# Rebalancing the first pairs of the convolution stage: tap copies moved between engines, PSUM banks reassigned for setup products and the second token mix, PE transposes for the values, and a reordered tail of the second layer norm

A Trainium2 kernel in raw Bass, reviewed for correctness before it was run.

## The reference

~~~python
import numpy as np
import jax
import jax.numpy as jnp
def _softmax(x, axis=-1):
    return jax.nn.softmax(x, axis=axis)
def _gelu(x):
    return jax.nn.gelu(x, approximate=True)
def _silu(x):
    return jax.nn.silu(x)
def _sigmoid(x):
    return jax.nn.sigmoid(x)
def _layernorm(x, axis=-1, eps=1e-05):
    m = jnp.mean(x, axis=axis, keepdims=True)
    v = jnp.var(x, axis=axis, keepdims=True)
    return (x - m) / jnp.sqrt(v + eps)
def _scatter_add(tgt, idx, src, axis=0):
    return tgt.at[idx].add(src)
def _segment_sum(src, seg, n):
    return jax.ops.segment_sum(src, seg, n)
kernel_name = 'mk_conv_attn_hybrid_d2_conv_nchw128_r4_a0959e'
def setup_inputs(seed: int=0):
    np.random.seed(seed)
    _w = jnp.asarray
    def _rec_inputs():
        import jax
        import jax.numpy as jnp
        _gk = jax.random.key(seed)
        x = -0.0002422 + 1 * jax.random.normal(jax.random.fold_in(_gk, 1), (32, 32, 16, 25), jnp.float32)
        return x
    x = _rec_inputs()
    def _L0_conv_setup():
        import jax, jax.numpy as jnp
        import numpy as np
        B, CIN, COUT, T, V = (32, 32, 32, 16, 25)
        CB = COUT // 4
        K = 5
        EPS = 1e-05
        def _bn(x, p):
            g, b, m, v = (p[0], p[1], p[2], p[3])
            s = g / jnp.sqrt(v + EPS)
            return x * s[None, :, None, None] + (b - m * s)[None, :, None, None]
        def _c1x1(x, W):
            return jnp.einsum('oc,bctv->botv', W, x)
        def _tconv(x, W, d):
            return jax.lax.conv_general_dilated(x, W[:, :, :, None], window_strides=(1, 1), padding=((2 * d, 2 * d), (0, 0)), rhs_dilation=(d, 1), dimension_numbers=('NCHW', 'OIHW', 'NCHW'))
        key = jax.random.key(seed)
        ks = iter(jax.random.split(key, 40))
        def adj(k):
            r = jax.random.uniform(k, (V, V))
            a = jnp.minimum(((r < 0.12) | (r.T < 0.12)).astype(jnp.float32) + jnp.eye(V, dtype=jnp.float32), 1.0)
            return a / jnp.maximum(a.sum(axis=1, keepdims=True), 1e-06)
        def bnp(k, c):
            k1, k2, k3, k4 = jax.random.split(k, 4)
            return jnp.stack([1.0 + 0.1 * jax.random.normal(k1, (c,)), 0.1 * jax.random.normal(k2, (c,)), 0.1 * jax.random.normal(k3, (c,)), jax.random.uniform(k4, (c,), minval=0.5, maxval=1.5)])
        def w(k, shape, fan_in):
            return jax.random.normal(k, shape) * (1.0 / np.sqrt(fan_in))
        inp = {'x': jax.random.normal(next(ks), (B, CIN, T, V), dtype=jnp.float32), 'A_learned': jax.random.normal(next(ks), (V, V), dtype=jnp.float32), 'A_flat': adj(next(ks)), 'A_intra': adj(next(ks)), 'A_inter': adj(next(ks)), 'Wgc': w(next(ks), (COUT, CIN), CIN), 'bn_gc': bnp(next(ks), COUT), 'Wb1': w(next(ks), (CB, COUT), COUT), 'bn_b1': bnp(next(ks), CB), 'Wt1': w(next(ks), (CB, CB, K), CB * K), 'bn_t1': bnp(next(ks), CB), 'Wb2': w(next(ks), (CB, COUT), COUT), 'bn_b2': bnp(next(ks), CB), 'Wt2': w(next(ks), (CB, CB, K), CB * K), 'bn_t2': bnp(next(ks), CB), 'Wb3': w(next(ks), (CB, COUT), COUT), 'bn_b3': bnp(next(ks), CB), 'bn_p3': bnp(next(ks), CB), 'Wb4': w(next(ks), (CB, COUT), COUT), 'bn_b4': bnp(next(ks), CB)}
        return inp
    _L0_conv_all = _L0_conv_setup()
    _L0_conv_in = {k: v for k, v in _L0_conv_all.items() if k in ('A_learned', 'A_flat', 'A_intra', 'A_inter', 'Wgc', 'bn_gc', 'Wb1', 'bn_b1', 'Wt1', 'bn_t1', 'Wb2', 'bn_b2', 'Wt2', 'bn_t2', 'Wb3', 'bn_b3', 'bn_p3', 'Wb4', 'bn_b4')}
    del _L0_conv_all
    def _L1_attn_setup():
        import jax, jax.numpy as jnp
        import numpy as np
        EMBED_DIM = 32
        GAMMA = 1.0
        B, S = (4, 1024)
        key = jax.random.key(seed)
        ks = jax.random.split(key, 6)
        return {'inputs': jax.random.normal(ks[0], (B, S, EMBED_DIM), dtype=jnp.float32), 'rotation_params': jax.random.normal(ks[1], (EMBED_DIM * EMBED_DIM,), dtype=jnp.float32), 'entangle_params': jax.random.normal(ks[2], (EMBED_DIM * EMBED_DIM,), dtype=jnp.float32), 'Wq': jax.random.normal(ks[3], (EMBED_DIM, EMBED_DIM), dtype=jnp.float32) / np.sqrt(EMBED_DIM), 'Wk': jax.random.normal(ks[4], (EMBED_DIM, EMBED_DIM), dtype=jnp.float32) / np.sqrt(EMBED_DIM), 'Wv': jax.random.normal(ks[5], (EMBED_DIM, EMBED_DIM), dtype=jnp.float32) / np.sqrt(EMBED_DIM)}
    _L1_attn_all = _L1_attn_setup()
    _L1_attn_in = {k: v for k, v in _L1_attn_all.items() if k in ('rotation_params', 'entangle_params', 'Wq', 'Wk', 'Wv')}
    del _L1_attn_all
    def _L1_ffn_setup():
        import jax, jax.numpy as jnp
        import numpy as np
        BN_EPS = 1e-05
        key = jax.random.key(seed)
        k1, k2, k3 = jax.random.split(key, 3)
        B, T, I, H = (16, 512, 32, 32)
        x = jax.random.normal(k1, (B, T, I), dtype=jnp.float32)
        W = jax.random.normal(k2, (H, I), dtype=jnp.float32) * (1.0 / np.sqrt(I))
        V = jnp.linalg.qr(jax.random.normal(k3, (H, H), dtype=jnp.float32))[0]
        gamma = jnp.ones((H,), dtype=jnp.float32)
        beta = jnp.zeros((H,), dtype=jnp.float32)
        return {'x': x, 'W': W, 'V': V, 'gamma': gamma, 'beta': beta}
    _L1_ffn_all = _L1_ffn_setup()
    _L1_ffn_in = {k: v for k, v in _L1_ffn_all.items() if k in ('W', 'V', 'gamma', 'beta')}
    del _L1_ffn_all
    return {'x': x, 'L0_conv_A_learned': _L0_conv_in['A_learned'], 'L0_conv_A_flat': _L0_conv_in['A_flat'], 'L0_conv_A_intra': _L0_conv_in['A_intra'], 'L0_conv_A_inter': _L0_conv_in['A_inter'], 'L0_conv_Wgc': _L0_conv_in['Wgc'], 'L0_conv_bn_gc': _L0_conv_in['bn_gc'], 'L0_conv_Wb1': _L0_conv_in['Wb1'], 'L0_conv_bn_b1': _L0_conv_in['bn_b1'], 'L0_conv_Wt1': _L0_conv_in['Wt1'], 'L0_conv_bn_t1': _L0_conv_in['bn_t1'], 'L0_conv_Wb2': _L0_conv_in['Wb2'], 'L0_conv_bn_b2': _L0_conv_in['bn_b2'], 'L0_conv_Wt2': _L0_conv_in['Wt2'], 'L0_conv_bn_t2': _L0_conv_in['bn_t2'], 'L0_conv_Wb3': _L0_conv_in['Wb3'], 'L0_conv_bn_b3': _L0_conv_in['bn_b3'], 'L0_conv_bn_p3': _L0_conv_in['bn_p3'], 'L0_conv_Wb4': _L0_conv_in['Wb4'], 'L0_conv_bn_b4': _L0_conv_in['bn_b4'], 'L1_attn_rotation_params': _L1_attn_in['rotation_params'], 'L1_attn_entangle_params': _L1_attn_in['entangle_params'], 'L1_attn_Wq': _L1_attn_in['Wq'], 'L1_attn_Wk': _L1_attn_in['Wk'], 'L1_attn_Wv': _L1_attn_in['Wv'], 'L1_ffn_W': _L1_ffn_in['W'], 'L1_ffn_V': _L1_ffn_in['V'], 'L1_ffn_gamma': _L1_ffn_in['gamma'], 'L1_ffn_beta': _L1_ffn_in['beta']}
def reference(x, L0_conv_A_learned, L0_conv_A_flat, L0_conv_A_intra, L0_conv_A_inter, L0_conv_Wgc, L0_conv_bn_gc, L0_conv_Wb1, L0_conv_bn_b1, L0_conv_Wt1, L0_conv_bn_t1, L0_conv_Wb2, L0_conv_bn_b2, L0_conv_Wt2, L0_conv_bn_t2, L0_conv_Wb3, L0_conv_bn_b3, L0_conv_bn_p3, L0_conv_Wb4, L0_conv_bn_b4, L1_attn_rotation_params, L1_attn_entangle_params, L1_attn_Wq, L1_attn_Wk, L1_attn_Wv, L1_ffn_W, L1_ffn_V, L1_ffn_gamma, L1_ffn_beta):
    import jax
    import jax.numpy as jnp
    def _L0_conv_ref(x, A_learned, A_flat, A_intra, A_inter, Wgc, bn_gc, Wb1, bn_b1, Wt1, bn_t1, Wb2, bn_b2, Wt2, bn_t2, Wb3, bn_b3, bn_p3, Wb4, bn_b4):
        import jax, jax.numpy as jnp
        import numpy as np
        B, CIN, COUT, T, V = (32, 32, 32, 16, 25)
        CB = COUT // 4
        K = 5
        EPS = 1e-05
        def _bn(x, p):
            g, b, m, v = (p[0], p[1], p[2], p[3])
            s = g / jnp.sqrt(v + EPS)
            return x * s[None, :, None, None] + (b - m * s)[None, :, None, None]
        def _c1x1(x, W):
            return jnp.einsum('oc,bctv->botv', W, x)
        def _tconv(x, W, d):
            return jax.lax.conv_general_dilated(x, W[:, :, :, None], window_strides=(1, 1), padding=((2 * d, 2 * d), (0, 0)), rhs_dilation=(d, 1), dimension_numbers=('NCHW', 'OIHW', 'NCHW'))
        res = x
        h = CIN // 2
        x = jnp.concatenate([x[:, :h], jnp.einsum('bctv,vw->bctw', x[:, h:], A_flat)], axis=1)
        x = jnp.concatenate([jnp.einsum('bctv,vw->bctw', x[:, :h], A_intra), jnp.einsum('bctv,vw->bctw', x[:, h:], A_inter)], axis=1)
        Al = jnp.abs(A_learned)
        d = jnp.maximum(Al.sum(axis=1), 1e-06) ** (-0.5)
        An = d[:, None] * Al * d[None, :]
        x_agg = jnp.einsum('bctv,vw->bctw', x, An)
        y = jax.nn.relu(_bn(_c1x1(x + x_agg, Wgc), bn_gc))
        b1 = _bn(_tconv(jax.nn.relu(_bn(_c1x1(y, Wb1), bn_b1)), Wt1, 1), bn_t1)
        b2 = _bn(_tconv(jax.nn.relu(_bn(_c1x1(y, Wb2), bn_b2)), Wt2, 2), bn_t2)
        p = jax.nn.relu(_bn(_c1x1(y, Wb3), bn_b3))
        p = jax.lax.reduce_window(p, -jnp.inf, jax.lax.max, (1, 1, 3, 1), (1, 1, 1, 1), ((0, 0), (0, 0), (1, 1), (0, 0)))
        b3 = _bn(p, bn_p3)
        b4 = _bn(_c1x1(y, Wb4), bn_b4)
        out = jnp.concatenate([b1, b2, b3, b4], axis=1)
        return jax.nn.relu(out + res)
    def _L1_attn_ref(inputs, rotation_params, entangle_params, Wq, Wk, Wv):
        import jax, jax.numpy as jnp
        import numpy as np
        EMBED_DIM = 32
        GAMMA = 1.0
        B, S = (4, 1024)
        D = EMBED_DIM
        rot = rotation_params.reshape(D, -1)
        ent = entangle_params.reshape(D, -1)
        rotated = jnp.einsum('bsd,de->bse', inputs, rot)
        entangled = jnp.einsum('bsd,de->bse', inputs, ent)
        Q = jnp.einsum('bsd,ed->bse', rotated, Wq)
        K = jnp.einsum('bsd,ed->bse', entangled, Wk)
        V = jnp.einsum('bsd,ed->bse', inputs, Wv)
        q2 = jnp.sum(Q * Q, axis=-1)
        k2 = jnp.sum(K * K, axis=-1)
        qk = jnp.einsum('bqd,bkd->bqk', Q, K)
        dist2 = q2[:, :, None] + k2[:, None, :] - 2.0 * qk
        scores = jnp.exp(-GAMMA * dist2)
        attn = jax.nn.softmax(scores, axis=-1)
        return jnp.einsum('bqk,bkd->bqd', attn, V)
    def _L1_ffn_ref(x, W, V, gamma, beta):
        import jax, jax.numpy as jnp
        import numpy as np
        BN_EPS = 1e-05
        B, T, H = (x.shape[0], x.shape[1], W.shape[0])
        Wx = jnp.einsum('bti,hi->bth', x, W)
        flat = Wx.reshape(B * T, H)
        mean = jnp.mean(flat, axis=0)
        var = jnp.var(flat, axis=0)
        Wx = ((flat - mean) * jax.lax.rsqrt(var + BN_EPS) * gamma + beta).reshape(B, T, H)
        Vt = V.T
        def step(yt, wx_t):
            yt = jax.nn.sigmoid(wx_t + yt @ Vt)
            return (yt, yt)
        y0 = jnp.zeros((B, H), dtype=Wx.dtype)
        _, ys = jax.lax.scan(step, y0, jnp.swapaxes(Wx, 0, 1))
        return jnp.swapaxes(ys, 0, 1)
    def _gn(v, G=32, eps=1e-05):
        B_, C_, H_, W_ = v.shape
        g = v.reshape(B_, G, C_ // G, H_, W_)
        m = jnp.mean(g, axis=(2, 3, 4), keepdims=True)
        s = jnp.var(g, axis=(2, 3, 4), keepdims=True)
        return ((g - m) / jnp.sqrt(s + eps)).reshape(v.shape)
    def _ln_c(v, eps=1e-06):
        m = jnp.mean(v, axis=1, keepdims=True)
        s = jnp.var(v, axis=1, keepdims=True)
        return (v - m) / jnp.sqrt(s + eps)
    def _ln_t(v, eps=1e-05):
        m = jnp.mean(v, axis=-1, keepdims=True)
        s = jnp.var(v, axis=-1, keepdims=True)
        return (v - m) / jnp.sqrt(s + eps)
    def _to_tokens(v):
        B_, C_, H_, W_ = v.shape
        return v.reshape(B_, C_, H_ * W_).transpose(0, 2, 1)
    def _from_tokens(t, like):
        B_, C_, H_, W_ = like.shape
        return t.transpose(0, 2, 1).reshape(B_, C_, H_, W_)
    x = _L0_conv_ref(x, L0_conv_A_learned, L0_conv_A_flat, L0_conv_A_intra, L0_conv_A_inter, L0_conv_Wgc, L0_conv_bn_gc, L0_conv_Wb1, L0_conv_bn_b1, L0_conv_Wt1, L0_conv_bn_t1, L0_conv_Wb2, L0_conv_bn_b2, L0_conv_Wt2, L0_conv_bn_t2, L0_conv_Wb3, L0_conv_bn_b3, L0_conv_bn_p3, L0_conv_Wb4, L0_conv_bn_b4)
    t = _to_tokens(x)
    t = t + _L1_attn_ref(_ln_t(t), L1_attn_rotation_params, L1_attn_entangle_params, L1_attn_Wq, L1_attn_Wk, L1_attn_Wv)
    t = t + _L1_ffn_ref(_ln_t(t), L1_ffn_W, L1_ffn_V, L1_ffn_gamma, L1_ffn_beta)
    x = _from_tokens(t, x)
    return x
_drawn_inputs = setup_inputs
def setup_inputs(seed=0):
    import zlib
    import numpy as np
    out = dict(_drawn_inputs(seed))
    spreads = {'L1_ffn_gamma': (1.0, 0.587), 'L1_ffn_beta': (0.0, 0.549)}
    factors = {}
    for name, (base, spread) in spreads.items():
        noise = np.random.default_rng([zlib.crc32(name.encode()), seed]).standard_normal(out[name].shape)
        drawn = base * np.exp(spread * noise) if base else spread * noise
        out[name] = jnp.asarray(drawn.astype(out[name].dtype))
    for name, factor in factors.items():
        out[name] = (out[name] * factor).astype(out[name].dtype)
    return out
~~~

## The kernel before

This version passed the check below.

Parts that the change does not touch are left out, as marked.

~~~python
from contextlib import ExitStack
import numpy as np
import concourse.bass as bass
from concourse import mybir
F32 = mybir.dt.float32
BF16 = mybir.dt.bfloat16
I32 = mybir.dt.int32
ALU = mybir.AluOpType
ACT = mybir.ActivationFunctionType
B, C, T, V = 32, 32, 16, 25
N = T * V
NB = 4
G = B // NB
PAIRS = G // 2
P = NB * C
BR, CB, K = 4, C // 4, 5
CH = C // 2
TT, MT = 4, 100
OUTER = (-2, -1, 1, 2)
PAD = 4 * V
EPS = 1e-5
L = 10
NC = N // L
PLACES = 8
ROOM = 4
SKIP = 2
FILL = 256
FILLS_FIRST = 6
COLS = G * NC
CHAINS = ((0, 3), (3, 6), (6, 8))
WIDE = 3 * NC
FULL = N // P
TAIL = N - FULL * P
TILES = NB * FULL + 1
UNITS = FULL + 1
PROB = TILES * N
RB = 8
EP = 3
TWO_ONES = float(np.frombuffer(np.uint32(0x3F803F80).tobytes(), np.float32)[0])
ARENA = 13300
MEET = (2.0 ** -18) ** 2
COLUMNS = {}
# ... lines 43 to 47 left out
LATE_W = _place(0, ("center", P), ("mean", P), ("wT", P), ("w", P), ("vT", P), ("avg4", P), ("tail_ones", P),
                ("mix", P), ("branch", P), ("taps", 2 * P), ("middle", P), ("rotT", P), ("wqT", P), ("entT", P),
                ("wkT", P), ("wvT", P), ("sel", C))
ALL_W = _place(LATE_W, ("al", MT), ("alT", MT), ("intraT", MT), ("interT", MT), ("flatT", MT), ("ident", P),
               ("bn_g", 3), ("bn_b", 3), ("bn_m", 3), ("bn_v", 3), ("keep", 3), ("pass", 3), ("not_first", 1),
               ("third", 1), ("gamma", 1), ("beta", 1), ("eps", 1), ("ones", C))
def build(nc, x_tok, x, consts, out):
    with ExitStack() as ctx:
        def sb(name, shape, dt=F32):
            return ctx.enter_context(nc.sbuf_tensor(name, shape, dt))
        def sem(name):
            return ctx.enter_context(nc.semaphore(name))
# ... lines 60 to 77 left out
        de = nc.dram_tensor("de", [PAIRS, P, N], BF16, kind="Internal").ap()
        scaled = nc.dram_tensor("scaled", [G, P, N], F32, kind="Internal").ap()
# ... lines 80 to 84 left out
        ps = ctx.enter_context(nc.psum_tensor("ps", [P, 8, 512], F32))
# ... lines 86 to 123 left out
        S_GC, S_Z, S_POST = 0, 1, 2
        plain_ready = sem("plain_ready")
        early_in, late_in, x_tok_in, x_in, e_out, sums_out, sums_in, out_done = (
            sem(n) for n in ("early_in", "late_in", "x_tok_in", "x_in", "e_out", "sums_out", "sums_in", "out_done"))
        e_in = [sem(f"e_in{i}") for i in range(PAIRS)]
        zeroed, abs_done, dve_c, act_c, pe_c, mlo_ready, prep_done, bn_ready, rows_ready, w2_made, w2_ready = (
            sem(n) for n in ("zeroed", "abs_done", "dve_c", "act_c", "pe_c", "mlo_ready", "prep_done", "bn_ready",
                             "rows_ready", "w2_made", "w2_ready"))
        (v_mixed, y0_ready, mixed, y_ready, branched, zp_ready, mx_ready, u_ready, u_act, pooled, tapped, ts_ready,
         t0_ready) = (
            sem(n) for n in ("v_mixed", "y0_ready", "mixed", "y_ready", "branched", "zp_ready", "mx_ready",
                             "u_ready", "u_act", "pooled", "tapped", "ts_ready", "t0_ready"))
        (centered, sq_ready, var_done, ln_ready, rstd_ready, xl_ready, kq_done, k1_ready, q1_ready,
         k_squared, q_copied, v_done, v_ready, vt_ready, e_done, es_ready, e_step, e_ready) = (
# ... lines 138 to 140 left out
        (s_done, st_done, e1_done, et_done, p_ready, pv_done, us_ready, spread_done, w2_done, rden_ready, nrm_ready, t1_ready) = (
            sem(n) for n in ("s_done", "st_done", "e1_done", "et_done", "p_ready", "pv_done", "us_ready", "spread_done", "w2_done",
                             "rden_ready", "nrm_ready", "t1_ready"))
        wc_done, wc_ready, centered2, cen_ready, sq2_ready, var2_done, ln2_ready, rs2_ready, wx_done, u2_ready, stat_ready = (
            sem(n) for n in ("wc_done", "wc_ready", "centered2", "cen_ready", "sq2_ready", "var2_done", "ln2_ready", "rs2_ready",
                             "wx_done", "u2_ready", "stat_ready"))
        log_ready = sem("log_ready")
        bn_c, bn_pe, bn_act, primed, cmp_c, cmp_pe, flag_ok, added = (
            sem(n) for n in ("bn_c", "bn_pe", "bn_act", "primed", "cmp_c", "cmp_pe", "flag_ok", "added"))
        start_ok = [sem(f"start_ok{h}") for h in range(len(CHAINS))]
        seeded = [sem(f"seeded{h}") for h in range(len(CHAINS))]
        pre = [sem(f"pre{h}") for h in range(len(CHAINS))]
        y_ok = [sem(f"y_ok{h}") for h in range(len(CHAINS))]
        E_LOADS = 2 * NB
        WARM_FIRST, WARM = 10, 2
        PRIMED = ROOM * WIDE
        PRIME_ORDER = (0, 2, 4, 1, 3, 5)
        FILL_BANK, SMALL_BANK = 6, 7
        LAST_STEP_ADDS = L - 1 + len(CHAINS)
        def by_step(t, s):
            return t[:, :, :].rearrange("p g (c s) -> p s (g c)", s=L)[:, bass.ds(s, 1), :].rearrange("p o n -> p (o n)")
        TAIL_BANK, PV_BANK, SUM_BANK, NORM_BANK = 4, 5, 6, 7
        LAST_W2, LAST_WX, LAST_NORM = {G - 2: 0, G - 1: 1}, {G - 3: 3, G - 2: 0, G - 1: 5}, {G - 2: 2, G - 1: 4}
        def place(sweep, s):
            return s - SKIP - 1 if sweep == 0 else s % PLACES
        def step_slot(h, p, steps=1):
            width = (CHAINS[h][1] - CHAINS[h][0]) * NC
            return ps[:, 2 * h + p // ROOM, width * (p % ROOM):width * (p % ROOM + steps)]
        def seed_count(sweep, s):
            return s // ROOM + (PLACES // ROOM + 1) * sweep if sweep else (s - SKIP - 1) // ROOM + 1
        def y_part(h, s):
            return yb[:, s, CHAINS[h][0]:CHAINS[h][1], :].rearrange("p g c -> p (g c)")
        def apart(eng):
            eng.wait_ge(early_in, 16)
        ACT_TAPS = (2, 3)
        def tap_input(par, j, k):
            o = PAD + V * OUTER[k] * (j + 1)
            return tap_in[par][j][C * k:C * k + C, :], zp[par][C * j:C * j + C, o:o + N]
        def at(t, g):
            return t[:, bass.ds(g, 1), :].rearrange("p o n -> p (o n)")
        block = ctx.enter_context(nc.Block())
        @block.sync
        def _(sp):
            sp.dma_start(cst[:, LATE_W:], consts[:, LATE_W:]).then_inc(early_in, 16)
            def load_tokens(i):
                sp.dma_start(xks[0:MT], x_tok[2 * i:2 * i + 2].rearrange("g p n -> p g n")).then_inc(x_tok_in, 16)
            def store_entropies(i):
                sp.wait_ge(e_ready, i + 1)
                sp.dma_start(de[i], ep[:, 2, :]).then_inc(e_out, 16)
            def spread_entropies(i, n):
                sp.wait_ge(e_out, 16 * (i + 1))
                dst = (ek, eq)[n]
                for b in range(NB):
                    sp.dma_start(
                        dst[C * b + EP * n:C * b + EP * n + EP, 2 * i:2 * i + 2, :],
                        de[i].rearrange("(g m r) n -> r g m n", g=2, m=2)[
                            RB * b:RB * b + EP, :, n, :]).then_inc(e_in[i], 16)
# ... lines 198 to 222 left out
            def store_output(sums):
                for h, (lo, hi) in enumerate(CHAINS):
                    sp.wait_ge(added, LAST_STEP_ADDS * (sums - 1) + L + h)
                    sp.dma_start(out[lo:hi].rearrange("g p n -> p g n"), outs[:, lo:hi, :]).then_inc(out_done, 16)
                sp.wait_ge(out_done, 16 * len(CHAINS) * sums)
            store_output(1)
            sp.wait_ge(flag_ok, 1)
# ... lines 230 to 232 left out
        def _(pool):
# ... lines 234 to 236 left out
            for n, (t, v) in enumerate(fills):
                if n:
                    pool.wait_ge(zeroed, n)
                nc.gpsimd.memset(t, v).then_inc(zeroed, 1)
            pool.wait_ge(zeroed, len(fills))
            pool.wait_ge(early_in, 16)
            def square_parts(i):
# ... lines 244 to 265 left out
        def _(act):
            nc.scalar.preload_act_table_set("natural_log_exp_and_others")
            act.wait_ge(early_in, 16)
            nc.scalar.activation(dd, c_("al", MT), ACT.Abs, accum_out=rowsum)
            nc.scalar.activation(t2, c_("alT", MT), ACT.Abs).then_inc(abs_done, 1)
            nc.scalar.activation(bn_ln, c_("bn_v"), ACT.Ln, bias=c_("eps")).then_inc(act_c, 1)
            act.wait_ge(act_c, 1)
# ... lines 273 to 280 left out
                    act.wait_ge(mixed, 2 * i + par + 1)
                    nc.scalar.activation(y4[par], ps[:, 2 * par + 1, 0:N], ACT.Relu, bias=bn_h2[:, S_GC:S_GC + 1],
                                         scale=bn_s2[:, S_GC:S_GC + 1]).then_inc(y_ready, 1)
            def z_part(par, lo, hi, f):
                return nc.scalar.activation(zp[par][lo:hi, PAD:PAD + N], ps[lo:hi, 2 * par, 0:N], f,
                                            bias=bn_h2[lo:hi, S_Z:S_Z + 1], scale=bn_s2[lo:hi, S_Z:S_Z + 1])
            def branches(i):
                for par in range(2):
                    act.wait_ge(branched, 2 * i + par + 1)
                    z_part(par, 0, 96, ACT.Relu).then_inc(zp_ready, 1)
                for par in range(2):
                    act.wait_ge(zp_ready, 2 * i + par + 1)
                    for k in ACT_TAPS:
                        last = nc.scalar.copy(*tap_input(par, 1, k))
                    last.then_inc(u_act, 1)
                    z_part(par, 96, P, ACT.Identity).then_inc(plain_ready, 1)
            def t_relu(i):
                for par in range(2):
                    g = 2 * i + par
                    act.wait_ge(ts_ready, g + 1)
                    nc.scalar.activation(at(t0, g), ts[par], ACT.Relu,
                                         bias=bn_h2[:, S_POST:S_POST + 1]).then_inc(t0_ready, 1)
            def squares(i):
                for par in range(2):
                    act.wait_ge(centered, 2 * i + par + 1)
# ... lines 306 to 314 left out
            def kq_copies(i):
                for par in range(2):
                    g = 2 * i + par
                    act.wait_ge(kq_done, g + 1)
                    for dst, s, n, ready in ((kf, sqk, 4, k1_ready), (qf, sqq, 5, q1_ready)):
                        nc.scalar.copy(dst[:, g, :], ps[:, n + 2 * par, 0:N])
                        nc.scalar.activation(s[par], ps[:, n + 2 * par, 0:N], ACT.Square).then_inc(ready, 1)
            def v_copy(g, bank):
                act.wait_ge(v_done, g + 1)
                nc.scalar.copy(vst[:, g, :, 0:C - 1],
                               ps[:, bank, 0:TILES * C].rearrange("p (t c) -> p t c", c=C)[:, :, 0:C - 1]).then_inc(
                                   v_ready, 1)
            def v_copies(i):
# ... lines 328 to 357 left out
            def inner(g, q):
                act.wait_ge(s_done, FULL * g + q + 1)
                nc.scalar.activation(prob[g % 2][:, NB * q:NB * q + NB, :], ps[:, 0:NB, 0:N], ACT.Exp,
                                     scale=2.0).then_inc(e1_done, 1)
# ... lines 362 to 365 left out
            def outer(g, q):
                act.wait_ge(e1_done, FULL * g + q + 1)
                p = prob[g % 2][:, NB * q:NB * q + NB, :]
                nc.scalar.activation(p, p, ACT.Exp).then_inc(p_ready, 1)
            def outer_tail(g):
                act.wait_ge(et_done, g + 1)
                p = prob[g % 2][:, TILES - 1, :]
                nc.scalar.activation(p, p, ACT.Exp).then_inc(p_ready, 1)
            def norm2(g, step):
                bank = LAST_NORM.get(g, NORM_BANK)
                if step == 0:
                    act.wait_ge(centered2, g + 1)
                    if g < G - 2:
                        act.wait_ge(var2_done, g)
                    nc.scalar.activation(squares_of.get(g, sq2), ps[:, bank, 0:N], ACT.Square).then_inc(sq2_ready, 1)
                elif step == 1:
                    act.wait_ge(var2_done, g + 1)
                    if 0 < g < G - 3:
                        act.wait_ge(u2_ready, g)
                    elif g == G - 2:
                        act.wait_ge(u2_ready, G - 3)
                    nc.scalar.activation(roots_of.get(g, rs2), ps[:, bank, 0:N], ACT.Ln, bias=c_("eps")).then_inc(ln2_ready, 1)
                else:
                    act.wait_ge(ln2_ready, g + 1)
                    nc.scalar.activation(roots_of.get(g, rs2), roots_of.get(g, rs2), ACT.Exp, scale=-0.5).then_inc(rs2_ready, 1)
# ... lines 391 to 396 left out
            def weights(g):
# ... lines 398 to 404 left out
                if g > 2:
                    norm2(g - 3, 1)
                    norm2(g - 3, 2)
                outer(g, 0)
                inner(g, 2)
# ... lines 410 to 414 left out
            outer(0, 0)
            kq_squares(PAIRS - 1)
            inner(0, 2)
            outer(0, 1)
            e_copies(PAIRS - 1)
            for g in range(1, G):
                weights(g)
            inner_tail(G - 1)
            outer(G - 1, 2)
            outer_tail(G - 1)
            last_reciprocals(G - 2)
            last_reciprocals(G - 1)
            for g in range(G - 3, G):
                norm2(g, 0)
            for g in range(G - 3, G):
                for step in range(1, 3):
                    norm2(g, step)
            act.wait_ge(bn_c, 3)
            nc.scalar.activation(lnv, nvar, ACT.Ln, bias=c_("eps"), scale=-1.0).then_inc(bn_act, 1)
            act.wait_ge(bn_act, 1)
            nc.scalar.activation(rsv, lnv, ACT.Exp, scale=-0.5).then_inc(bn_act, 1)
            nc.scalar.preload_act_table_set("sigmoid_and_others")
            def step(h, sweep, s):
                nc.scalar.activation(y_part(h, s + 1), step_slot(h, place(sweep, s)), ACT.Sigmoid).then_inc(y_ok[h], 1)
            def steps(base):
                for s in range(L):
                    for h in range(len(CHAINS)):
                        act.wait_ge(pre[h], base + s)
                        step(h, 1, s)
            act.wait_ge(bn_c, 6)
            for h, (lo, hi) in enumerate(CHAINS):
                nc.scalar.activation(y_part(h, SKIP + 1), ul[:, SKIP, lo:hi, :].rearrange("p g c -> p (g c)"),
                                     ACT.Sigmoid, bias=shf_first, scale=scl).then_inc(y_ok[h], 1)
            for s in range(SKIP + 1, L):
                for h in range(len(CHAINS)):
                    act.wait_ge(pre[h], s - SKIP)
                    step(h, 0, s)
            act.wait_ge(cmp_c, 1)
            steps(L - SKIP)
# ... lines 454 to 458 left out
        def _(dve):
# ... lines 460 to 467 left out
            dve.wait_ge(act_c, 4)
            link(nc.vector.tensor_scalar(dd, c_("ident", MT)[:, 0:MT], dcol, None, ALU.mult))
            link(nc.vector.tensor_tensor(bn_s, bn_r, c_("bn_g"), ALU.mult))
            link(nc.vector.tensor_tensor(bn_ms, bn_s, c_("bn_m"), ALU.mult))
            link(nc.vector.tensor_tensor(bn_h, c_("bn_b"), bn_ms, ALU.subtract))
            dve.wait_ge(pe_c, 1)
            link(nc.vector.scalar_tensor_tensor(out=ia, in0=ps[0:MT, 2, 0:MT], scalar=dcol,
                                                in1=c_("ident", MT)[:, 0:MT], op0=ALU.mult, op1=ALU.add))
            link(nc.vector.tensor_tensor(bn_h2, bn_h, c_("keep"), ALU.mult))
            link(nc.vector.tensor_tensor(bn_s, bn_s, c_("keep"), ALU.mult))
            link(nc.vector.tensor_tensor(bn_s2, bn_s, c_("pass"), ALU.add))
            dve.sem_inc(bn_ready, 1)
            dve.wait_ge(pe_c, 3)
            nc.vector.tensor_copy(mlo[:, 0, :], ps[0:MT, 2, 0:MT])
            link(nc.vector.tensor_copy(t2, ps[0:MT, 3, 0:MT]))
            dve.wait_ge(pe_c, 4)
            nc.vector.tensor_copy(mlo[:, 1, :], ps[0:MT, 0, 0:MT]).then_inc(mlo_ready, 1)
            dve.wait_ge(zeroed, 4)
            def y_copy(i):
                for par in range(2):
                    dve.wait_ge(v_mixed, 2 * i + par + 1)
                    nc.vector.tensor_copy(y0[par], ps[:, 2 * par, 0:N]).then_inc(y0_ready, 1)
            def tap_inputs(i):
                for par in range(2):
                    g = 2 * i + par
                    z = zp[par]
                    dve.wait_ge(zp_ready, g + 1)
                    nc.vector.tensor_tensor(mx[par][64:96, :], z[64:96, PAD - V:PAD - V + N],
                                            z[64:96, PAD + V:PAD + V + N], ALU.max).then_inc(mx_ready, 1)
                    for j in range(2):
                        for k in range(len(OUTER)):
                            if j == 0 or k not in ACT_TAPS:
                                last = nc.vector.tensor_copy(*tap_input(par, j, k))
                        last.then_inc(u_ready, 1)
                    dve.wait_ge(mx_ready, g + 1)
                    mid = z[64:96, PAD:PAD + N]
                    nc.vector.tensor_tensor(mid, mid, mx[par][64:96, :], ALU.max).then_inc(pooled, 1)
            def add_x(i):
                for par in range(2):
                    dve.wait_ge(tapped, 2 * i + par + 1)
                    nc.vector.scalar_tensor_tensor(out=ts[par], in0=ps[:, 2 * par + 1, 0:N],
                                                   scalar=bn_s2[:, S_POST:S_POST + 1], in1=at(t0, 2 * i + par),
                                                   op0=ALU.mult, op1=ALU.add).then_inc(ts_ready, 1)
            def norm(i):
                for par in range(2):
                    g = 2 * i + par
                    dve.wait_ge(rstd_ready, g + 1)
                    nc.vector.tensor_tensor(xl[par], ps[:, 4 + 2 * par, 0:N], rstd[par],
                                            ALU.mult).then_inc(xl_ready, 1)
            y_copy(0)
            dve.wait_ge(pe_c, 6)
            nc.vector.tensor_copy(aq[:, 0, :], ps[:, 6, 0:P])
            nc.vector.tensor_copy(aq[:, 1, :], ps[:, 7, 0:P]).then_inc(prep_done, 1)
            tap_inputs(0)
            dve.wait_ge(wc_done, 1)
            nc.vector.tensor_copy(wc[:, :], ps[:, 5, 0:P]).then_inc(wc_ready, 1)
            dve.wait_ge(x_in, 16)
            add_x(0)
            nc.vector.tensor_copy(
                last_row[:, :].rearrange("p (b c) -> p b c", b=NB),
                c_("ident").rearrange("p (b c) -> p b c", b=NB)[:, :, C - 1:C].to_broadcast([P, NB, C])).then_inc(
                    rows_ready, 1)
            dve.wait_ge(rows_ready, 1)
            nc.vector.tensor_tensor(rest[:, :], c_("ident"), last_row[:, :], ALU.subtract).then_inc(rows_ready, 1)
            for i in range(PAIRS - 1):
                y_copy(i + 1)
                norm(i)
                tap_inputs(i + 1)
                add_x(i + 1)
            norm(PAIRS - 1)
            for par in range(2):
                dve.wait_ge(kq_done, G - 1 + par)
                nc.vector.tensor_copy(qf[:, G - 2 + par, :], ps[:, 5 + 2 * par, 0:N]).then_inc(q_copied, 1)
                dve.wait_ge(k_squared, par + 1)
                nc.vector.tensor_copy(kf[:, G - 2 + par, :], ps[:, 4 + 2 * par, 0:N]).then_inc(k1_ready, 1)
            for par in range(2):
                dve.wait_ge(v_done, G - 1 + par)
                nc.vector.tensor_copy(vst[:, G - 2 + par, :, 0:C - 1],
# ... lines 546 to 567 left out
            def quotient(g):
                bank = LAST_W2.get(g, SUM_BANK)
                dve.wait_ge(w2_done, g + 1)
                dve.wait_ge(rden_ready, g + 1)
                if g > 0:
                    dve.wait_ge(t1_ready, g)
                nc.vector.tensor_tensor(nrm, ps[:, bank, 0:N], rden, ALU.mult).then_inc(nrm_ready, 1)
            def residual(g):
                dve.wait_ge(nrm_ready, g + 1)
                nc.vector.tensor_tensor(at(t0, g), at(t0, g), nrm, ALU.add).then_inc(t1_ready, 1)
            def project2(g):
                bank = LAST_WX.get(g, NORM_BANK)
                dve.wait_ge(wx_done, g + 1)
                dve.wait_ge(rs2_ready, g + 1)
                nc.vector.tensor_tensor(ul[:, :, g, :],
                                        ps[:, bank, 0:N].rearrange("p (c s) -> p s c", s=L),
                                        roots_of.get(g, rs2).rearrange("p (c s) -> p s c", s=L), ALU.mult).then_inc(u2_ready, 1)
            def stats(g):
# ... lines 586 to 633 left out
            FIRST = ((SKIP + 1, SKIP + 1 + ROOM), (SKIP + 1 + ROOM, L))
            LATER = ((0, ROOM), (ROOM, 2 * ROOM))
# ... lines 636 to 651 left out
            def add_residual(base, seeding=False):
                for j in range(L - 1):
                    if seeding and j == ROOM:
                        last_seeds(base)
                    for h in range(len(CHAINS)):
                        dve.wait_ge(y_ok[h], base + j + 1)
                    nc.vector.tensor_tensor(by_step(outs, j), by_step(t0, j),
# ... lines 659 to 675 left out
            with dve.If(dve.value_load(flag[0:1, 0:1], min_val=0, max_val=1) != 0):
                with dve.Fori(0, NC - 1) as k:
                    for h in range(len(CHAINS)):
                        chain(h, 2 * L - SKIP + L * k)
                        for lo, hi in LATER:
                            seed(h, 1, lo, hi)
                    last_seeds(2 * L - SKIP + L * k)
                for h in range(len(CHAINS)):
                    dve.wait_ge(y_ok[h], 2 * L - SKIP + L * (NC - 1))
                dve.wait_ge(out_done, 16 * len(CHAINS))
                add_residual(2 * L - SKIP + L * (NC - 2))
        @block.tensor
        def _(pe):
            mm_ = nc.tensor.matmul
            def warm():
                mm_(ps[0:PAD, 4, 0:PAD], zp[0][:, 0:PAD], zp[0][:, 0:PAD], start=True, stop=True)
# ... lines 692 to 694 left out
            pe.wait_ge(dve_c, 2)
            mm_(ps[0:MT, 2, 0:MT], t2, dd, start=True, stop=True).then_inc(pe_c, 1)
            for _ in range(WARM):
                warm()
            pe.wait_ge(dve_c, 6)
            mm_(ps[0:MT, 2, 0:MT], c_("intraT", MT), ia, start=True, stop=True).then_inc(pe_c, 1)
            mm_(ps[0:MT, 3, 0:MT], c_("interT", MT), ia, start=True, stop=True).then_inc(pe_c, 1)
            for _ in range(WARM):
                warm()
            pe.wait_ge(dve_c, 10)
            mm_(ps[0:MT, 0, 0:MT], c_("flatT", MT), t2, start=True, stop=True).then_inc(pe_c, 1)
            for _ in range(WARM):
                warm()
            pe.wait_ge(mlo_ready, 1)
            def mix_v(i):
                pe.wait_ge(x_tok_in, 16 * i + 16)
                for par in range(2):
                    if i > 0:
                        pe.wait_ge(plain_ready, 2 * i + par - 1)
                    if i > 1:
                        pe.wait_ge(v_ready, 2 * i + par - 3)
                    for tt in range(TT):
                        for h in range(2):
                            o = P * tt + NB * CH * h
                            last = mm_(ps[NB * CH * h:NB * CH * (h + 1), 2 * par, MT * tt:MT * tt + MT],
                                       xk[par][0:MT, o:o + NB * CH], mlo[:, h, :], start=True, stop=True,
                                       skip_group_check=True)
                    last.then_inc(v_mixed, 1)
            def mix_c(i):
                for par in range(2):
                    pe.wait_ge(y0_ready, 2 * i + par + 1)
                    if i > 0:
                        pe.wait_ge(ts_ready, 2 * i + par - 1)
                    mm_(ps[:, 2 * par + 1, 0:N], c_("mix"), y0[par], start=True, stop=True).then_inc(mixed, 1)
            def branches(i):
                for par in range(2):
                    pe.wait_ge(y_ready, 2 * i + par + 1)
                    mm_(ps[:, 2 * par, 0:N], c_("branch"), y4[par], start=True, stop=True).then_inc(branched, 1)
            def taps(i, pars=(0, 1)):
                for par in pars:
                    o = COLUMNS["taps"][0]
                    for j in range(2):
                        pe.wait_ge(u_ready, 2 * (2 * i + par) + j + 1)
                        if j:
                            pe.wait_ge(u_act, 2 * i + par + 1)
                        mm_(ps[:, 2 * par + 1, 0:N], cst[:, o + P * j:o + P * j + P], tap_in[par][j],
                            start=(j == 0), stop=False)
                    pe.wait_ge(pooled, 2 * i + par + 1)
                    pe.wait_ge(plain_ready, 2 * i + par + 1)
                    mm_(ps[:, 2 * par + 1, 0:N], c_("middle"), zp[par][:, PAD:PAD + N],
                        start=False, stop=True).then_inc(tapped, 1)
            def center(i):
                for par in range(2):
                    g = 2 * i + par
                    pe.wait_ge(t0_ready, g + 1)
                    if i > 0:
                        pe.wait_ge(k1_ready, g - 1)
                    mm_(ps[:, 4 + 2 * par, 0:N], c_("center"), at(t0, g), start=True, stop=True).then_inc(centered, 1)
            def variance(i):
                for par in range(2):
                    g = 2 * i + par
                    pe.wait_ge(sq_ready, g + 1)
                    if i > 0:
                        pe.wait_ge(es_ready, g - 1)
                    mm_(ps[:, 5 + 2 * par, 0:N], c_("mean"), sq[par], start=True, stop=True).then_inc(var_done, 1)
            def project_kq(i):
                for par in range(2):
                    pe.wait_ge(xl_ready, 2 * i + par + 1)
                    mm_(ps[:, 4 + 2 * par, 0:N], aq[:, 1, :], xl[par], start=True, stop=True)
                    mm_(ps[:, 5 + 2 * par, 0:N], aq[:, 0, :], xl[par], start=True, stop=True).then_inc(kq_done, 1)
            def value_products(g, bank):
                for k in range(FULL):
                    mm_(ps[:, bank, P * k:P * k + P], xl[g % 2][:, P * k:P * k + P], c_("ident"),
                        start=True, stop=True, skip_group_check=True)
                for b in range(NB):
                    last = mm_(ps[C * b:C * b + C, bank, P * FULL:P * FULL + C], xl[g % 2][:, N - C:N],
                               c_("ident")[:, C * b:C * b + C], start=True, stop=True, skip_group_check=True)
                last.then_inc(v_done, 1)
            def values_early(i, par):
                pe.wait_ge(plain_ready, 2 * (i + 1) + par + 1)
                value_products(2 * i + par, 2 * par)
            def entropies(i):
                pe.wait_ge(q1_ready, 2 * i + 2)
                for par in range(2):
                    for n, s in enumerate((sqk, sqq)):
                        o = 2 * C * par + C * n
                        last = mm_(ps[o:o + C, 5 + 2 * par, 0:N], c_("sel"), s[par], start=True, stop=True,
                                   skip_group_check=True)
                    last.then_inc(e_done, 1)
            def project_v(i):
                for par in range(2):
                    g = 2 * i + par
                    pe.wait_ge(k1_ready, g + 1)
                    value_products(g, 4 + 2 * par)
                    pe.wait_ge(q1_ready, g + 1)
                    for n, s in enumerate((sqk, sqq)):
                        o = 2 * C * par + C * n
                        last = mm_(ps[o:o + C, 5 + 2 * par, 0:N], c_("sel"), s[par], start=True, stop=True,
                                   skip_group_check=True)
                    last.then_inc(e_done, 1)
            mix_v(0)
            pe.wait_ge(late_in, 16)
            mix_c(0)
            mm_(ps[:, 6, 0:P], c_("rotT"), c_("wqT"), start=True, stop=True).then_inc(pe_c, 1)
            mm_(ps[:, 7, 0:P], c_("entT"), c_("wkT"), start=True, stop=True).then_inc(pe_c, 1)
            mm_(ps[:, 5, 0:P], c_("center"), c_("wT"), start=True, stop=True).then_inc(wc_done, 1)
            branches(0)
            pe.wait_ge(prep_done, 1)
            taps(0)
            for i in range(PAIRS - 1):
                mix_v(i + 1)
                center(i)
                mix_c(i + 1)
                variance(i)
                branches(i + 1)
                project_kq(i)
                for par in range(2):
                    values_early(i, par)
                    taps(i + 1, (par,))
                entropies(i)
            def scores(g, q):
                if q == 0:
                    pe.wait_ge(k1_ready, g + 1)
                    pe.wait_ge(q1_ready, g + 1)
                    pe.wait_ge(e_in[g // 2], 16 * E_LOADS)
                if FULL * g + q:
                    pe.wait_ge(e1_done, FULL * g + q)
                for b in range(NB):
                    mm_(ps[:, b, 0:N], kf[C * b:C * b + C, g, P * q:P * q + P], qf[C * b:C * b + C, g, :],
                        start=True, stop=False)
                for b in range(NB):
                    r = slice(C * b, C * b + 2 * EP)
                    last = mm_(ps[:, b, 0:N], ek[r, g, P * q:P * q + P], eq[r, g, :], start=False, stop=True)
                last.then_inc(s_done, 1)
            def tail_scores(g):
                if g > 0:
                    pe.wait_ge(et_done, g)
                for b in range(NB):
                    o = slice(C * b, C * b + C)
                    mm_(ps[o, TAIL_BANK, 0:N], kf[o, g, N - C:N], qf[o, g, :], start=True, stop=False,
                        skip_group_check=True)
                for b in range(NB):
                    r = slice(C * b, C * b + 2 * EP)
                    last = mm_(ps[C * b:C * b + C, TAIL_BANK, 0:N], ek[r, g, N - C:N], eq[r, g, :], start=False,
                               stop=True, skip_group_check=True)
                last.then_inc(st_done, 1)
            def products(g, k):
                if k == 0 and g > 0:
                    pe.wait_ge(us_ready, g)
                pe.wait_ge(p_ready, UNITS * g + k + 1)
                for b in range(NB):
                    mm_(ps[C * b:C * b + C, PV_BANK, 0:N], vst[:, g, NB * k + b, :], prob[g % 2][:, NB * k + b, :],
                        start=(k == 0), stop=False, skip_group_check=True)
            def tail_products(g):
                pe.wait_ge(vt_ready, g + 1)
                pe.wait_ge(p_ready, UNITS * (g + 1))
                mm_(ps[:, PV_BANK, 0:N], vt[:, g, :], prob[g % 2][:, TILES - 1, :], start=False, stop=True,
                    skip_group_check=True).then_inc(pv_done, 1)
            def spread_sums(g):
                pe.wait_ge(us_ready, g + 1)
# ... lines 855 to 866 left out
            def center2(g):
                bank = LAST_NORM.get(g, NORM_BANK)
                pe.wait_ge(t1_ready, g + 1)
                if g > 0 and bank == NORM_BANK:
                    pe.wait_ge(u2_ready, g)
                mm_(ps[:, bank, 0:N], c_("center"), t0[:, g, :], start=True, stop=True).then_inc(centered2, 1)
            def variance2(g):
                bank = LAST_NORM.get(g, NORM_BANK)
                pe.wait_ge(sq2_ready, g + 1)
                mm_(ps[:, bank, 0:N], c_("mean"), squares_of.get(g, sq2), start=True, stop=True).then_inc(var2_done, 1)
            def project2(g):
                bank = LAST_WX.get(g, NORM_BANK)
                if bank == NORM_BANK:
                    pe.wait_ge(ln2_ready, g + 1)
                elif g == G - 2:
                    pe.wait_ge(nrm_ready, G - 1)
                mm_(ps[:, bank, 0:N], wc[:, :], t0[:, g, :], start=True, stop=True).then_inc(wx_done, 1)
            center(PAIRS - 1)
            scores(0, 0)
# ... lines 886 to 896 left out
            products(0, 0)
            pe.wait_ge(wc_ready, 1)
            for g in range(1, G):
                scores(g, 1)
# ... lines 901 to 933 left out
            project2(G - 1)
            def prime(bank):
                mm_(ps[:, bank, 0:PRIMED], ek[:, 0, 0:P], ek[:, 0:2, :].rearrange("p b n -> p (b n)")[:, 0:PRIMED],
                    start=True, stop=True).then_inc(primed, 1)
# ... lines 938 to 944 left out
            for _ in range(FILLS_FIRST):
                fill()
            def step(h, sweep, s):
                mm_(step_slot(h, place(sweep, s)), c_("vT"), y_part(h, s), start=False, stop=True,
                    skip_group_check=True).then_inc(pre[h], 1)
            def steps(sweep):
                for s in range(L):
# ... lines 952 to 976 left out
def _constants(i):
# ... lines 978 to 989 left out
    bn[:, :, 0] = np.tile(i["L0_conv_bn_gc"], (1, NB))
    for j, name in enumerate(("bn_b1", "bn_b2", "bn_b3", "bn_b4")):
        bn[:, C * j:C * j + C, 1] = np.tile(i["L0_conv_" + name], (1, NB))
# ... lines 993 to 1004 left out
    put("gamma", np.tile(i["L1_ffn_gamma"], NB)[:, None])
    put("beta", np.tile(i["L1_ffn_beta"], NB)[:, None])
# ... lines 1007 to 1041 left out
    put("avg4", np.tile(np.eye(C, dtype=f) / NB, (NB, NB)))
    return m
def kernel(**inputs):
# ... lines 1045 to 1052 left out
    args = [nc.dram_tensor(k, a.shape, F32, kind="ExternalInput").ap() for k, a in arrays.items()]
    out = nc.dram_tensor("out", (G, P, N), F32, kind="ExternalOutput").ap()
# ... lines 1055 to 1058 left out
~~~

## The change

The change shortens the start of the pipeline. In the first pair the Scalar engine takes most of the second stack of tap copies. The three setup products share bank 4, so the second pair's token mix can run early into the idle banks 5 and 7. The value tiles are turned with PE transposes instead of full matmuls against the identity. At the end of attention, group G-3 finishes its second normalisation before the Scalar engine takes up the squares of the last group.

~~~diff
--- before.py
+++ after.py
@@ -172,8 +172,13 @@
             return yb[:, s, CHAINS[h][0]:CHAINS[h][1], :].rearrange("p g c -> p (g c)")
         def apart(eng):
             eng.wait_ge(early_in, 16)
         ACT_TAPS = (2, 3)
+        FIRST_ACT_TAPS = ((1, 2, 3), (0, 1, 2, 3))
+        def act_taps(i, par):
+            return FIRST_ACT_TAPS[par] if i == 0 else ACT_TAPS
+        def mixed_bank(i, par):
+            return 5 + 2 * par if i == 1 else 2 * par
         def tap_input(par, j, k):
             o = PAD + V * OUTER[k] * (j + 1)
             return tap_in[par][j][C * k:C * k + C, :], zp[par][C * j:C * j + C, o:o + N]
         def at(t, g):
@@ -289,9 +294,9 @@
                     act.wait_ge(branched, 2 * i + par + 1)
                     z_part(par, 0, 96, ACT.Relu).then_inc(zp_ready, 1)
                 for par in range(2):
                     act.wait_ge(zp_ready, 2 * i + par + 1)
-                    for k in ACT_TAPS:
+                    for k in act_taps(i, par):
                         last = nc.scalar.copy(*tap_input(par, 1, k))
                     last.then_inc(u_act, 1)
                     z_part(par, 96, P, ACT.Identity).then_inc(plain_ready, 1)
             def t_relu(i):
@@ -423,11 +428,14 @@
             outer(G - 1, 2)
             outer_tail(G - 1)
             last_reciprocals(G - 2)
             last_reciprocals(G - 1)
-            for g in range(G - 3, G):
-                norm2(g, 0)
-            for g in range(G - 3, G):
+            norm2(G - 3, 0)
+            norm2(G - 2, 0)
+            for step in range(1, 3):
+                norm2(G - 3, step)
+            norm2(G - 1, 0)
+            for g in range(G - 2, G):
                 for step in range(1, 3):
                     norm2(g, step)
             act.wait_ge(bn_c, 3)
             nc.scalar.activation(lnv, nvar, ACT.Ln, bias=c_("eps"), scale=-1.0).then_inc(bn_act, 1)
@@ -485,21 +493,23 @@
             dve.wait_ge(zeroed, 4)
             def y_copy(i):
                 for par in range(2):
                     dve.wait_ge(v_mixed, 2 * i + par + 1)
-                    nc.vector.tensor_copy(y0[par], ps[:, 2 * par, 0:N]).then_inc(y0_ready, 1)
+                    nc.vector.tensor_copy(y0[par], ps[:, mixed_bank(i, par), 0:N]).then_inc(y0_ready, 1)
             def tap_inputs(i):
                 for par in range(2):
                     g = 2 * i + par
                     z = zp[par]
                     dve.wait_ge(zp_ready, g + 1)
                     nc.vector.tensor_tensor(mx[par][64:96, :], z[64:96, PAD - V:PAD - V + N],
                                             z[64:96, PAD + V:PAD + V + N], ALU.max).then_inc(mx_ready, 1)
-                    for j in range(2):
-                        for k in range(len(OUTER)):
-                            if j == 0 or k not in ACT_TAPS:
-                                last = nc.vector.tensor_copy(*tap_input(par, j, k))
-                        last.then_inc(u_ready, 1)
+                    mine = [[tap_input(par, j, k) for k in range(len(OUTER)) if j == 0 or k not in act_taps(i, par)]
+                            for j in range(2)]
+                    for stack in mine:
+                        for dst, src in stack:
+                            last = nc.vector.tensor_copy(dst, src)
+                        if stack:
+                            last.then_inc(u_ready, 1 if mine[1] else 2)
                     dve.wait_ge(mx_ready, g + 1)
                     mid = z[64:96, PAD:PAD + N]
                     nc.vector.tensor_tensor(mid, mid, mx[par][64:96, :], ALU.max).then_inc(pooled, 1)
             def add_x(i):
@@ -515,23 +525,25 @@
                     nc.vector.tensor_tensor(xl[par], ps[:, 4 + 2 * par, 0:N], rstd[par],
                                             ALU.mult).then_inc(xl_ready, 1)
             y_copy(0)
             dve.wait_ge(pe_c, 6)
-            nc.vector.tensor_copy(aq[:, 0, :], ps[:, 6, 0:P])
-            nc.vector.tensor_copy(aq[:, 1, :], ps[:, 7, 0:P]).then_inc(prep_done, 1)
+            dve.wait_ge(wc_done, 1)
+            nc.vector.tensor_copy(aq[:, 0, :], ps[:, 4, 0:P])
+            nc.vector.tensor_copy(aq[:, 1, :], ps[:, 4, P:2 * P]).then_inc(prep_done, 1)
+            nc.vector.tensor_copy(wc[:, :], ps[:, 4, 2 * P:3 * P]).then_inc(wc_ready, 1)
             tap_inputs(0)
-            dve.wait_ge(wc_done, 1)
-            nc.vector.tensor_copy(wc[:, :], ps[:, 5, 0:P]).then_inc(wc_ready, 1)
             dve.wait_ge(x_in, 16)
             add_x(0)
+            y_copy(1)
             nc.vector.tensor_copy(
                 last_row[:, :].rearrange("p (b c) -> p b c", b=NB),
                 c_("ident").rearrange("p (b c) -> p b c", b=NB)[:, :, C - 1:C].to_broadcast([P, NB, C])).then_inc(
                     rows_ready, 1)
             dve.wait_ge(rows_ready, 1)
             nc.vector.tensor_tensor(rest[:, :], c_("ident"), last_row[:, :], ALU.subtract).then_inc(rows_ready, 1)
             for i in range(PAIRS - 1):
-                y_copy(i + 1)
+                if i:
+                    y_copy(i + 1)
                 norm(i)
                 tap_inputs(i + 1)
                 add_x(i + 1)
             norm(PAIRS - 1)
@@ -708,16 +720,16 @@
             pe.wait_ge(mlo_ready, 1)
             def mix_v(i):
                 pe.wait_ge(x_tok_in, 16 * i + 16)
                 for par in range(2):
-                    if i > 0:
+                    if i > 1:
                         pe.wait_ge(plain_ready, 2 * i + par - 1)
                     if i > 1:
                         pe.wait_ge(v_ready, 2 * i + par - 3)
                     for tt in range(TT):
                         for h in range(2):
                             o = P * tt + NB * CH * h
-                            last = mm_(ps[NB * CH * h:NB * CH * (h + 1), 2 * par, MT * tt:MT * tt + MT],
+                            last = mm_(ps[NB * CH * h:NB * CH * (h + 1), mixed_bank(i, par), MT * tt:MT * tt + MT],
                                        xk[par][0:MT, o:o + NB * CH], mlo[:, h, :], start=True, stop=True,
                                        skip_group_check=True)
                     last.then_inc(v_mixed, 1)
             def mix_c(i):
@@ -728,8 +740,10 @@
                     mm_(ps[:, 2 * par + 1, 0:N], c_("mix"), y0[par], start=True, stop=True).then_inc(mixed, 1)
             def branches(i):
                 for par in range(2):
                     pe.wait_ge(y_ready, 2 * i + par + 1)
+                    if i == 1:
+                        pe.wait_ge(plain_ready, par + 1)
                     mm_(ps[:, 2 * par, 0:N], c_("branch"), y4[par], start=True, stop=True).then_inc(branched, 1)
             def taps(i, pars=(0, 1)):
                 for par in pars:
                     o = COLUMNS["taps"][0]
@@ -748,28 +762,32 @@
                     g = 2 * i + par
                     pe.wait_ge(t0_ready, g + 1)
                     if i > 0:
                         pe.wait_ge(k1_ready, g - 1)
+                    else:
+                        pe.wait_ge(wc_ready, 1)
                     mm_(ps[:, 4 + 2 * par, 0:N], c_("center"), at(t0, g), start=True, stop=True).then_inc(centered, 1)
             def variance(i):
                 for par in range(2):
                     g = 2 * i + par
                     pe.wait_ge(sq_ready, g + 1)
                     if i > 0:
                         pe.wait_ge(es_ready, g - 1)
+                    else:
+                        pe.wait_ge(y0_ready, 2 + par + 1)
                     mm_(ps[:, 5 + 2 * par, 0:N], c_("mean"), sq[par], start=True, stop=True).then_inc(var_done, 1)
             def project_kq(i):
                 for par in range(2):
                     pe.wait_ge(xl_ready, 2 * i + par + 1)
                     mm_(ps[:, 4 + 2 * par, 0:N], aq[:, 1, :], xl[par], start=True, stop=True)
                     mm_(ps[:, 5 + 2 * par, 0:N], aq[:, 0, :], xl[par], start=True, stop=True).then_inc(kq_done, 1)
             def value_products(g, bank):
                 for k in range(FULL):
-                    mm_(ps[:, bank, P * k:P * k + P], xl[g % 2][:, P * k:P * k + P], c_("ident"),
-                        start=True, stop=True, skip_group_check=True)
+                    nc.tensor.transpose(ps[:, bank, P * k:P * k + P], xl[g % 2][:, P * k:P * k + P], c_("ident"))
                 for b in range(NB):
-                    last = mm_(ps[C * b:C * b + C, bank, P * FULL:P * FULL + C], xl[g % 2][:, N - C:N],
-                               c_("ident")[:, C * b:C * b + C], start=True, stop=True, skip_group_check=True)
+                    o = slice(C * b, C * b + C)
+                    last = mm_(ps[o, bank, P * FULL:P * FULL + C], xl[g % 2][:, N - C:N],
+                               c_("ident")[:, o], start=True, stop=True, skip_group_check=True)
                 last.then_inc(v_done, 1)
             def values_early(i, par):
                 pe.wait_ge(plain_ready, 2 * (i + 1) + par + 1)
                 value_products(2 * i + par, 2 * par)
@@ -794,16 +812,21 @@
                     last.then_inc(e_done, 1)
             mix_v(0)
             pe.wait_ge(late_in, 16)
             mix_c(0)
-            mm_(ps[:, 6, 0:P], c_("rotT"), c_("wqT"), start=True, stop=True).then_inc(pe_c, 1)
-            mm_(ps[:, 7, 0:P], c_("entT"), c_("wkT"), start=True, stop=True).then_inc(pe_c, 1)
-            mm_(ps[:, 5, 0:P], c_("center"), c_("wT"), start=True, stop=True).then_inc(wc_done, 1)
+            mm_(ps[:, 4, 2 * P:3 * P], c_("center"), c_("wT"), start=True, stop=True,
+                skip_group_check=True).then_inc(wc_done, 1)
+            mm_(ps[:, 4, 0:P], c_("rotT"), c_("wqT"), start=True, stop=True,
+                skip_group_check=True).then_inc(pe_c, 1)
+            mm_(ps[:, 4, P:2 * P], c_("entT"), c_("wkT"), start=True, stop=True,
+                skip_group_check=True).then_inc(pe_c, 1)
             branches(0)
+            mix_v(1)
             pe.wait_ge(prep_done, 1)
             taps(0)
             for i in range(PAIRS - 1):
-                mix_v(i + 1)
+                if i:
+                    mix_v(i + 1)
                 center(i)
                 mix_c(i + 1)
                 variance(i)
                 branches(i + 1)
~~~

## The check

The check is the build for the chip, then a run in the instruction-level simulator with its race detector on. The run must end, and the outputs must be finite and agree with the reference within bounds. The ways it can end:

A. it passes
B. a data race: two accesses to the same memory (SBUF, PSUM or DRAM) that nothing orders, a PSUM bank conflict among them
C. a semaphore race: a wait that different increments can meet, or an increment or clear that is not ordered with a wait and can change what the wait sees
D. deadlock or hang: instructions wait on each other for ever, whether the build finds the cycle, the simulator stops, or the run times out
E. NaN or inf turns up in an output or on the way
F. wrong values: finite, but they differ from the reference by more than the check allows
G. a read of memory that was never written or still holds another tile's data, or an access out of bounds
H. the build refuses the kernel: no space, an operand or instruction that the hardware rules do not allow, or a check of the builder such as low-precision accumulation
I. the chip stops the program with an error

## The review, before the run

**Tap copies and `u_ready`.**
- For i=0, par 0, ScalarE copies k=1,2,3 and VectorE's `mine[1]` holds k=0. `u_ready` goes 1, 2.
- For par 1, `mine[1]` is empty, so the last j=0 copy adds 2 and the count goes from 2 to 4. PE waits for 3 and 4, and both are met after the j=0 stack.
- From i=1 on, each par adds two single increments again (5, 6, ...).
- PE waits `u_act` at `2*i+par+1` before the j=1 product. ScalarE increments it once per par, after its last copy.
- At i=1 VectorE rewrites rows that ScalarE wrote at i=0. The chain is `u_act`, PE, `tapped`, then the wait in `add_x(0)`.
- ScalarE now reads the left pads of `zp`. The zero fill reaches it through `dve.wait_ge(zeroed, 4)`, `y0_ready` and `mixed`. The right pads already depended on that path.
- The increment of 2 on a compute instruction is the only one visible; everything else uses 1. The count is right, and the remaining question is whether the builder accepts it.

**Bank 4.**
- `warm()` wrote it earlier, on PE itself.
- The three products fill columns 0:128, 128:256 and 256:384. Each is a complete start/stop matmul, so a later `start` clears only written-bits and no data (the Trainium skill's PSUM page).
- VectorE waits `pe_c` 6 and `wc_done` 1 before reading. `pe_c` still reaches 4 in the setup and 6 here.
- The slices match: rot to `aq[:, 0]`, ent to `aq[:, 1]`, center·wT to `wc`.
- The next writer, `center(0)`, waits `wc_ready`, which follows the last of the three reads. Bank 6 is now unused before it.

**Banks 5 and 7, `mix_v(1)`.**
- The old setup products have left both banks, so no wait is needed before the write.
- All 128 partitions and columns 0:400 are written. `y_copy(1)` waits `v_mixed` 3 and 4, and reads through the same `mixed_bank`.
- `variance(0)` overwrites them after `y0_ready` 3 and 4.
- As far as `mix_c(0)`'s read goes, `y0` may be rewritten because PE ran `mix_c(0)` before `mix_v(1)`.

**Banks 0 and 2.** The `plain_ready` wait dropped from `mix_v(1)` returns in `branches(1)` as `par + 1`, the same value. For i=2, `mix_v` still waits `plain_ready` 3+par and `v_ready` 1+par.

**Banks 1 and 3.** `mix_c(1)` still waits `ts_ready` 1 and 2.

**Deadlock.**
- `mix_v(1)` now precedes `taps(0)` and needs `x_tok_in` at 32. The SP code for that load is not shown. Reusing the token buffer needs only `v_mixed` 2, which `mix_v(0)` supplies.
- VectorE's `y_copy(1)` follows `add_x(0)`, which needs `taps(0)`. PE does not need `y_copy(1)` until `mix_c(1)`. No cycle.

**Transposes.**
- `xl` was multiplied with `aq` and the float32 `ident`, and `sb` defaults to F32, so float32 in and float32 PSUM out agree.
- `in.T @ identity` is the same product as before, on 128×128 blocks.
- The four tail matmuls still write columns 384:416. The last of them increments `v_done`, after the transposes on the in-order engine.
- The transposes pass no `skip_group_check`, but the earlier groups in the banks are closed.

**Tail of `norm2`.**
- `sq2_ready` still counts groups 5, 6, 7; `ln2_ready` and `rs2_ready` keep the same order.
- Step 1 of group 5 needs `var2_done` 6, which comes from `variance2(5)` on `sq2_ready` 6. It does not need group 7's squares.
- Moving group 7's square later needs no buffer that was not already separate: the old order would have raced if group 5's root shared its storage.

Numerics are unchanged apart from exact transposes.

**Least trusted place:** `last.then_inc(u_ready, 1 if mine[1] else 2)`, with the hidden SP token load second. The Trainium skill's main page says compute semaphores go by 1. A single in-order producer leaves no ambiguity in the wait, so only a builder refusal would hurt.

A 79%, B 5%, C 3%, D 3%, E 1%, F 2%, G 1%, H 5%, I 1%.

Forecast: A

## The result

The version passed the check. It also gave the right result on a Trainium2 chip.

## Which parts matter

Each of these was run through the same check:

- the change without its part at lines 427 to 501 (from `for g in range(G - 3, G):`) of the kernel before: failed with a data race ("RaceCondition: Single-core race (core 0) / WRITE(arena) without proper synchronization with prior op WRITE(arena) which is DVE instruction #24, but this WRITE is only synchronized with DVE instructions through #14. / Prior Instruction I-919 : DVE TensorCopy out=[dt.float32@arena_set+429824:[[13300, 32], [1, 400]]] in=[dt.float32@arena_set+428274:[[13300, 32], [1, 400]]]  update:S[u_ready]++1")
- the change without its part at lines 519 to 533 (from `nc.vector.tensor_copy(aq[:, 0, :], ps[:, 6, 0:P])`) of the kernel before: read memory that it had not written, or went out of bounds ("RuntimeError: Attempt to read data for psum tensor ps (id: 1) accessed memory that's uninitialized")
- the change without its part at lines 767 to 805 (from `mm_(ps[:, bank, P * k:P * k + P], xl[g % 2][:, P * k:P * k + P], c_("i`) of the kernel before: read memory that it had not written, or went out of bounds ("RuntimeError: Attempt to read data for psum tensor ps (id: 1) accessed memory that's partially uninitialized")

## Why

**Tap copies.** In the first pair `act_taps` gives ScalarE k = 1, 2, 3 for par 0 and all four for par 1. VectorE's list `mine` is filtered by the same function, so in any one pair each row block of `tap_in[par][1]` has one writer.

The run without lines 427 to 501 shows what breaks when only ScalarE uses the new split. In the reported VectorE write, 429824 = 32·13300 + 4224, so the output starts at partition 32. The input also starts at partition 32. In `tap_input` that is k = 1 and j = 1, with the old loop's `u_ready` increment of 1. By the code, ScalarE then copies the same rows with nothing ordering the two. The message does not name the second writer.

**The `u_ready` count.** Par 0 adds 1 and 1. Par 1 has an empty second list and adds 2 at once through `last.then_inc(u_ready, 1 if mine[1] else 2)`, so the count reaches 4. With a 1 there (not run) it would stop at 3. VectorE's order is `tap_inputs(0)`, then `add_x(0)` with its wait for `tapped` 2, then `tap_inputs(1)`. In `taps(0)` TensorE waits for `u_ready` 4 before it can give `tapped` 2. TensorE would wait for VectorE, and VectorE for TensorE.

**Bank 4.** The three setup products lie at columns 0:128, 128:256 and 256:384. VectorE waits for `pe_c` 6 and `wc_done` 1 before it reads. The next writer, `center(0)`, has `pe.wait_ge(wc_ready, 1)`, which follows the last read.

Two runs show that both sides must agree:
- Without lines 519 to 533, VectorE reads bank 6. In the visible code that bank's first writer is then `center(0)`, which comes after `prep_done`, and the tool reports uninitialized memory.
- Without lines 767 to 805, VectorE reads bank 4 while the products go to 6, 7 and 5. In the visible code only `warm()` has written bank 4, at `ps[0:PAD, 4, 0:PAD]`, which is 100 by 100 of the 128 by 128 read. That fits the word "partially".

**Banks 5 and 7.** `mix_v(1)` writes them through `mixed_bank`, `y_copy(1)` reads them through the same function, and `variance(0)` waits for `y0_ready` 3 and 4 before overwriting. That wait repeats an order that already holds: `mix_c(1)` stands before `variance(0)` on TensorE and waits for `y0_ready` 3 and 4 itself.

**Banks 0 and 2.** The wait dropped from `mix_v(1)` was `plain_ready` at `2 * i + par - 1` = par + 1. It returns with the same value in `branches(1)`, which is now the next writer. `taps(0)`, earlier on TensorE, already waits for the same counts.

**Tail of `norm2`.** The root of group 5 needs `var2_done` 6, which `variance2(5)` gives after its wait for `sq2_ready` 6; that wait does not ask for group 7's square. If that root and group 7's square shared storage, the old order, which passed, would also have been unordered against the product that reads the square.

**What is not settled.** Each partial run drops several edits together. The reordered `norm2`, the PE transposes and the restored `plain_ready` wait were not tested alone. The race stopped the first run before the missing `mixed_bank` in `y_copy` was reported. The dtype of `xl`, the calls of `load_tokens` and the waits around them, TensorE's order of the last `variance2` calls, `squares_of` and `roots_of` are not printed. For these, only the pass and the chip run of the whole version speak.

## On a chip

A simulator pass alone would leave open how the chip takes an increment of 2 on a compute instruction, which the Trainium skill's main page puts at 1, and the real timing of the shared PSUM banks. Here the version also gave the right result on a Trainium2 chip, so that run answers both as far as one right result can.

## The review in hindsight

The forecast was right. The deciding step was following each moved buffer to its new writer, reader and next writer, with counts: "`u_ready` goes 1, 2" and then "from 2 to 4", `wc_ready` before `center(0)`, and `y0_ready` 3 and 4 before `variance(0)`. The partial runs touch the tap copies and bank 4: one raced on a second-stack tap copy, and two read setup products from a bank that was not, or only partly, written. None of them tests the count of `u_ready`. The review did not note that `mix_c(1)` and `taps(0)` already give the orders that the added waits in `variance(0)` and `branches(1)` ask for.

The least trusted place, the increment of 2, was accepted by the build, the simulator and the chip.

Two closings rested on inference. The float32 type of `xl` came from the default of `sb`, and "Reusing the token buffer needs only `v_mixed` 2" speaks of waits that are not printed; the body of `load_tokens` is printed, its calls are not. Both agree with the pass, and no run tests them alone. The argument that the old tail order "would have raced if group 5's root shared its storage" is sound, but very short: it leaves out that the old order let the root be written before group 7's variance product had to be finished.

## What to carry to other kernels

When a change moves copies from one engine to another, check that both engines' lists come from the same rule: with only the taking side changed, both engines write the same rows, which the check reported here as a race; with only the giving side changed (not run), neither engine writes them. When a product moves to another PSUM bank, change the writer and the reader together and find the bank's next writer. An old warm-up write in the new bank may cover only part of what is read. When a copy list can become empty, recount its semaphore against every wait.
